# A change to a kernel

A Trainium2 kernel in raw Bass. Each change is traced through the code before it is run; then its result is given, and at the end why.

## The inputs

From the reference program:

~~~python
kernel_name = 'mk_gnn_resnorm_d4_gnn_r8_3fb17f'
~~~

The reference program's inputs, by name, type and shape:

~~~text
x: float32 [6250, 64]
src: int32 [206250]
dst: int32 [206250]
edge_attr_64: float32 [206250, 64]
L0_gnn_M_W: float32 [64, 128]
L0_gnn_M_b: float32 [64]
L0_gnn_U_W: float32 [64, 128]
L0_gnn_U_b: float32 [64]
L1_gnn_W1: float32 [64, 32]
L1_gnn_b1: float32 [32]
L1_gnn_W2: float32 [32, 64]
L1_gnn_b2: float32 [64]
L2_gnn_W_node: float32 [64, 64]
L2_gnn_W_edge: float32 [64, 64]
L2_gnn_attn_query: float32 [4, 16]
L2_gnn_attn_key: float32 [4, 16]
L2_gnn_attn_edge: float32 [4, 16]
L2_gnn_bias: float32 [64]
L3_gnn_W1: float32 [64, 64]
L3_gnn_b1: float32 [64]
L3_gnn_gamma1: float32 [64]
L3_gnn_beta1: float32 [64]
L3_gnn_W2: float32 [64, 64]
L3_gnn_b2: float32 [64]
L3_gnn_gamma2: float32 [64]
L3_gnn_beta2: float32 [64]
~~~

## The kernel

This version passes the check below. Parts that the changes do not touch are left out, as marked.

~~~python
import concourse.bass as bass
from concourse import mybir
from contextlib import ExitStack
F32 = mybir.dt.float32
BF16 = mybir.dt.bfloat16
F8 = mybir.dt.float8e4
I32 = mybir.dt.int32
ALU = mybir.AluOpType
ACT = mybir.ActivationFunctionType
AX = mybir.AxisListType.X
P = 125
D = 64
HEADS = 4
# ... lines 14 to 16 left out
BANK = 512
U = 22
BUFS = 3
# ... lines 20 to 42 stand in the diff
        def sb(name, shape, dt=F32):
            return ctx.enter_context(nc.sbuf_tensor(name, shape, dt))
        sems = {}
        def S(name):
            if name not in sems:
                sems[name] = ctx.enter_context(nc.semaphore(name))
            return sems[name]
# ... lines 50 to 56 stand in the diff
        query_table = dram("query_table", [N, HEADS])
        query_start = dram("query_start", [E + N, HEADS])
        srcI = sb("srcI", [P, J + BUFS * U], I32)
        keep = sb("keep", [P, J])
        edge_logit = sb("edge_logit", [P, J, HEADS])
        big = sb("big", [P, J * HEADS])
        spare = sb("spare", [128, N])
        cross_sel = spare[0:P, :]
        X = sb("X", [P, B, D])
        Tflat = sb("Tflat", [P, B * (D + 2 * HEADS)])
        Zflat = sb("Zflat", [P, B * (ROW2 + HEADS)])
        tmpf = sb("tmpf", [P, B * (ROW2 + HEADS + 1)])
# ... lines 69 to 78 left out
        ident = sb("ident", [128, 128])
        ones = sb("ones", [P, P])
        tri = sb("tri", [P, P])
        iotaP = sb("iotaP", [P, P], BF16)
# ... lines 83 to 87 left out
        WE = sb("WE", [128, 2 * (D + HEADS)])
# ... lines 89 to 101 left out
        nt = sb("nt", [P, 4, D])
        endI = sb("endI", [P, B], I32)
        startnI = sb("startnI", [P, B], I32)
        startI = sb("startI", [P, B], I32)
        firstI = sb("firstI", [P, 2], I32)
        nextI = sb("nextI", [P, 2], I32)
# ... lines 108 to 119 stand in the diff
        flagI = sb("flagI", [P, 1], I32)
        rs_in = sb("rs_in", [P, D])
        rs_out = sb("rs_out", [P, D])
        w0 = sb("w0", [P, HEADS])
        mrun = sb("mrun", [P, HEADS, U + 1])
# ... lines 125 to 132 stand in the diff
        hotP, hotB = [], []
        for n in range(2):
            hotP.append(big[:, o:o + HC * P // 2].bitcast(BF16).rearrange("p (j n) -> p j n", j=HC))
            o += HC * P // 2
            hotB.append(big[:, o:o + HC * B // 2].bitcast(BF16).rearrange("p (j n) -> p j n", j=HC))
            o += HC * B // 2
        assert o <= J * HEADS and HC % 2 == 0 and HSTEPS % 2 == 0
        XZ = big[:, 0:B * 2 * D].rearrange("p (b f) -> p b f", b=B)
        query = big[:, :].rearrange("p (j h) -> p j h", h=HEADS)
        dstI = Zflat[:, 0:J].bitcast(I32)
        JH = HIST_CHUNKS * HSTEPS * HC
# ... lines 144 to 157 stand in the diff
        def pairs_of_bytes(t):
            return t.bitcast(BF16)[:, 0:B * P // 2]
        def parts3(w):
            return big[:, 0:B * 3 * w // 2].bitcast(BF16).rearrange("p (b t f) -> p b t f", b=B, t=3)
        ps = ctx.enter_context(nc.psum_tensor("ps", [128, 8, BANK], F32))
# ... lines 163 to 199 left out
            us = LINEARS[name][0]
            return [us[i:i + GROUP] for i in range(0, len(us), GROUP)]
        BIASES = ("L0_gnn_M_b", "L0_gnn_U_b", "L1_gnn_b1", "L1_gnn_b2", "L2_gnn_bias", "L3_gnn_b1", "L3_gnn_gamma1",
# ... lines 203 to 209 stand in the diff
        block = ctx.enter_context(nc.Block())
        @block.sync
        def _(sp):
            dense = [None]
            def load(dst, src, sem="loaded"):
                sp.dma_start(dst, src).then_inc(S(sem), 16)
# ... lines 216 to 219 left out
            sp.wait_ge(S("zeroed"), 1)
# ... lines 221 to 223 left out
            for h in range(2):
                lo, hi = D * h, D * h + D
# ... lines 226 to 239 left out
            for m, name in enumerate(("edge", "key", "query")):
                row = a[f"L2_gnn_attn_{name}"].rearrange("(a h) d -> a (h d)", a=1)
                load(attn[:, m, :], row.to_broadcast([128, D]), "loaded_w")
            for m, name in enumerate(BIASES):
                v = a[name].rearrange("(a n) -> a n", a=1)
                w = v.shape[1]
                load(bias[:, m, 0:w], v.to_broadcast([P, w]), "loaded_w")
# ... lines 247 to 253 stand in the diff
            def gcn_loads(r, src):
                with sp.If(dense[0] == 1):
                    sp.wait_ge(S("parts_ready"), seq(r) + 1)
                    with sp.Fori(0, B // ABUFS) as i:
                        for k in range(ABUFS):
                            sp.wait_ge(S("a_used"), i * ABUFS + (seq(r) * B + k + 1))
                            sp.dma_start(pairs_of_bytes(abuf_space[k]),
                                         adjacency[bass.ds(i * ABUFS + k, 1), :, :].rearrange("a p n -> (a p) n")).then_inc(S(f"a{k}"), 16)
# ... lines 262 to 265 left out
            def load_edges(i, k):
                sp.wait_ge(S("xt_turned"), (i * BUFS + k) * 2 + 2)
                sp.dma_start(chunk3(xe[k % BUFS], D), edges[:, bass.ds(i * (BUFS * U) + k * U, U), :]).then_inc(S(f"xe{k % BUFS}"), 16)
            with sp.Fori(0, HIST_CHUNKS // BUFS) as i:
                for k in range(BUFS):
                    load_edges(i, k)
            load_edges(HIST_CHUNKS // BUFS, 0)
# ... lines 273 to 296 stand in the diff
            gcn_loads(1, T32)
            gcn_loads(2, T32)
            sp.wait_ge(S("table_ready"), 2)
            sp.dma_start(tables[3].rearrange("(b p) f -> p b f", p=P), T72[:, :, 0:ROW2]).then_inc(S("table"), 16)
            sp.dma_start(query_table.rearrange("(b p) f -> p b f", p=P), T72[:, :, ROW2:ROW2 + HEADS]).then_inc(S("query_table"), 16)
            sp.dma_start(query_start[0:E, :].rearrange("(p j) h -> p (j h)", p=P), big[:, :]).then_inc(S("query_zero"), 16)
            sp.wait_ge(S("query_put"), 16 * B)
            sp.dma_start(big[:, :], query_start[0:E, :].rearrange("(p j) h -> p (j h)", p=P)).then_inc(S("query_back"), 16)
            gcn_loads(4, T64)
            gcn_loads(5, T64)
            sp.wait_ge(S("result"), 1)
            sp.dma_start(out.rearrange("(b p) f -> p b f", p=P), X[:, :, :]).then_inc(S("out"), 16)
            sp.wait_ge(S("out"), 16)
        @block.gpsimd
        def _(g):
            g.memset(ident[:, :], 0.0).then_inc(S("pool_const"), 1)
            g.memset(ones[:, :], 1.0).then_inc(S("pool_const"), 1)
            g.iota(iotaP[:, :], pattern=[[1, P]], base=0, channel_multiplier=0, allow_small_or_imprecise_dtypes=True).then_inc(S("pool_const"), 1)
# ... lines 315 to 324 stand in the diff
                            pattern=[[1, P]], channel_multiplier=-1).then_inc(S("pool_const"), 1)
            g.affine_select(out=tri_incl[:, :], in_=ones[:, :], compare_op=ALU.is_ge, fill=0.0, base=0,
                            pattern=[[1, P]], channel_multiplier=-1).then_inc(S("pool_const"), 1)
            g.affine_select(out=shift4[:, :], in_=shift4[:, :], compare_op=ALU.not_equal, fill=1.0, base=1 - WIN,
                            pattern=[[-1, P]], channel_multiplier=1).then_inc(S("pool_const"), 1)
            def gather(dst, table, index, sem):
                g.indirect_dma_start(out=dst, out_offset=None, in_=table,
                                     in_offset=bass.IndirectOffsetOnAxis(ap=index, axis=0)).then_inc(sem, 16)
            def edge_pass(r):
# ... lines 334 to 345 stand in the diff
                g.wait_ge(S("ends_ready"), 1)
                g.wait_ge(PS("z_free", r), seq(r) + 1)
                for b in range(B):
                    gather(v3(Zflat, w)[:, b, :], sums[r], endI[:, b:b + 1], PS("nodes_gathered", r))
            for r in range(6):
                if r == 3:
                    g.wait_ge(S("query_zero"), 16)
                    for b in range(B):
                        g.indirect_dma_start(out=query_start, out_offset=bass.IndirectOffsetOnAxis(ap=startI[:, b:b + 1], axis=0),
                                             in_=T72[:, b, ROW2:ROW2 + HEADS], in_offset=None).then_inc(S("query_put"), 16)
# ... lines 356 to 364 left out
                if r == 0:
                    g.wait_ge(S("spare_free"), 1)
                    g.iota(cross_sel[:, :], pattern=[[1, N]], base=0, channel_multiplier=0,
                           allow_small_or_imprecise_dtypes=True).then_inc(S("cross_iota"), 1)
# ... lines 369 to 371 left out
        def _(pe):
            def linear(name):
                _, w, ncol = LINEARS[name]
                gs, base = groups(name), group_base[name]
                pe.wait_ge(S("in_" + name), 1)
                def turn(n):
# ... lines 378 to 380 left out
                    for i, u in enumerate(gs[n]):
                        last = pe.transpose(ps[:, q % 2, i * P:(i + 1) * P], u, ident[0:P, 0:P])
                    last.then_inc(S("lin_turned"), 1)
                turn(0)
                for n in range(len(gs)):
# ... lines 386 to 391 left out
                    for i in range(len(gs[n])):
                        last = pe.matmul(ps[0:P, 2 + q % 2, i * ncol:(i + 1) * ncol], lin_in[q % 2][:, i, :], w[:, 0:ncol],
                                         start=True, stop=True)
                    last.then_inc(S("lin_done"), 1)
            def crossing(r, rhs):
# ... lines 397 to 399 left out
                for b in range(B):
                    last = pe.matmul(ps[0:P, b // per, (b % per) * w:(b % per + 1) * w], cross_sel[:, b * P:(b + 1) * P], rhs,
                                     start=True, stop=True)
                last.then_inc(PS("cross_out", r), 1)
            def gcn_products(r, rhs):
                w = PASSW[r]
                with pe.If(dense == 1):
                    pe.wait_ge(S("parts_ready"), seq(r) + 1)
                    with pe.Fori(0, B // ABUFS) as i:
                        for k in range(ABUFS):
                            pe.wait_ge(S(f"a{k}"), (i + (seq(r) * (B // ABUFS) + 1)) * 16)
                            pe.wait_ge(S("a_taken"), i * ABUFS + (seq(r) * B + k + 1))
                            pe.sem_inc(S("a_begun"), 1)
                            for b in range(B):
                                last = pe.matmul(ps[0:P, k, 0:3 * w], abuf[k][:, b, :],
                                                 parts3(w)[:, b, :, :].rearrange("p t f -> p (t f)"), start=(b == 0), stop=(b == B - 1))
                            last.then_inc(S("a_used"), 1)
                with pe.Else():
                    crossing(r, rhs)
            def column_sums(n):
# ... lines 420 to 426 stand in the diff
            linear("message")
            pe.wait_ge(S("hist_zero"), 1)
            pe.matmul(ps[0:P, 7, 0:B], hotP[0][:, 0, :], hotB[0][:, 0, :], start=True, stop=False, skip_group_check=True).then_inc(S("hist_begun"), 1)
            pe.sem_inc(S("hot_used"), 2)
            pe.sem_inc(S("xt_turned"), 2 * BUFS)
            pe.sem_inc(S("a_used"), ABUFS)
            def turn_edges(i, k, h):
# ... lines 434 to 437 left out
                for u in HALVES[h]:
                    v = u - HALVES[h][0]
                    last = pe.transpose(ps[:, v // 4, (v % 4) * P:(v % 4 + 1) * P], xe[k % BUFS][:, u * 2 * D:(u + 1) * 2 * D], ident[0:P, 0:P])
                last.then_inc(S("xt_turned"), 1)
            def edge_products(i, k, h):
# ... lines 443 to 445 left out
                for u in HALVES[h]:
                    v = u - HALVES[h][0]
                    last = pe.matmul(ps[0:P, 2 + v // 3, (v % 3) * 136:(v % 3 + 1) * 136], xT[:, u, :], WE[:, :], start=True, stop=True)
                last.then_inc(S("edge_done"), 1)
            def hist(i, k, parts):
                for part in parts:
                    pe.wait_ge(S("hot_ready"), (i * BUFS + k) * HSTEPS + (part + 1))
                    for j in range(HC):
                        last = pe.matmul(ps[0:P, 7, 0:B], hotP[part % 2][:, j, :], hotB[part % 2][:, j, :], start=False, stop=False, skip_group_check=True)
# ... lines 455 to 462 stand in the diff
                    bank = pair_bank(w // 2)
                    hb = winhot[w % 4]
                    for c in range(2):
                        last = pe.matmul(ps[0:P, bank, WIN * B * (w % 2):WIN * B * (w % 2 + 1)],
# ... lines 467 to 474 stand in the diff
                        turn_edges(i, k, 1)
                        side(i, k, SIDE[side is windows][0])
                        edge_products(i, k, 1)
                        turn_edges(i, k + 1, 0)
                        side(i, k, SIDE[side is windows][1])
                        side(i, k, SIDE[side is windows][2])
# ... lines 481 to 487 left out
            pe.wait_ge(S("xt_copied"), 2 * CHUNKS + 2)
# ... lines 489 to 499 left out
            for m in range(6):
                last = pe.matmul(ps[0:P, m // 4, (m % 4) * P:(m % 4 + 1) * P], ones[:, :], v3(tmpf, P, 6)[:, m, :],
                                 start=True, stop=True)
            last.then_inc(S("diag_out"), 1)
# ... lines 504 to 513 left out
        def _(act):
            def linear(name):
                base = group_base[name]
# ... lines 517 to 524 left out
            def root(w=B):
                root_n[0] += 1
                act.wait_ge(S("root_in"), root_n[0])
                act.activation(rs_out[:, 0:w], rs_in[:, 0:w], ACT.Sqrt).then_inc(S("root_out"), 1)
            def expand(r, c, w):
                act.wait_ge(PS("keepc_ready", r), c + (seq(r) * CHUNKS + 1))
                act.copy(run3(factor, w)[:, :, 1:U + 1],
                         keepc[:, :].unsqueeze(1).to_broadcast([P, w, U])).then_inc(PS("factor_ready", r), 1)
            def store_rows(r, i, k, w):
                c = i * BUFS + k
                c1 = c + (seq(r) * CHUNKS + 1)
                act.wait_ge(PS("scanned", r), c1)
                act.wait_ge(PS("stored", r), c1 * 16)
                full = sums[r].shape[1]
                v = chunk3(rows, full)
                if full > w:
                    act.copy(v[:, :, w:full], mrun[:, :, 1:U + 1].rearrange("p h j -> p j h")).then_inc(S("rows_max"), 1)
                    act.wait_ge(S("rows_max"), c + 1)
                act.copy(v[:, :, 0:w], run3(runs, w)[:, :, 1:U + 1].rearrange("p f j -> p j f")).then_inc(PS("rows_ready", r), 1)
                act.wait_ge(PS("rows_ready", r), c + (seq(r) * CHUNKS + 2))
                act.dma_start(rowsof(r, i, k), v).then_inc(PS("stored", r), 16)
            for suffix in ("", "_gcn"):
                act.sem_inc(S("stored" + suffix), 16)
                act.sem_inc(S("rows_ready" + suffix), 1)
            for k in range(BUFS):
                act.sem_inc(S(f"block_stored{k}"), 16)
            act.sem_inc(S("win_copied"), 3)
            act.sem_inc(S("xt_copied"), 1)
            linear("message")
            def copy_turned(i, k, h):
                q = (i * BUFS + k) * 2 + h
                act.wait_ge(S("xt_turned"), q + (2 * BUFS + 1))
                act.wait_ge(S("edge_done"), q + 1)
                n, at = len(HALVES[h]), HALVES[h][0]
                act.copy(xT[:, at:at + 4, :], ps[:, 0, 0:4 * P].rearrange("p (u n) -> p u n", n=P))
                act.copy(xT[:, at + 4:at + n, :], ps[:, 1, 0:(n - 4) * P].rearrange("p (u n) -> p u n", n=P)).then_inc(S("xt_copied"), 1)
            def relu(i, k):
                v = run3(values, D)[:, :, 1:U + 1]
# ... lines 563 to 571 stand in the diff
                    act.sem_inc(S("copy_begun"), 1)
                    act.copy(ablock[k][:, :, 2 * p * WIN:(2 * p + n) * WIN].rearrange("p b (w d) -> p w d b", w=n),
                             ps[0:P, pair_bank(p), 0:n * WIN * B].rearrange("p (w d b) -> p w d b", w=n, d=WIN),
                             saturate=False).then_inc(S("win_copied"), 1)
# ... lines 576 to 596 stand in the diff
                    copy_windows(i, k, WIN_PAIRS[0])
                    check_counts(i, k, 0)
                    copy_windows(i, k, WIN_PAIRS[1])
                    copy_turned(i, k + 1, 0)
                    relu(i, k)
# ... lines 602 to 608 stand in the diff
            dense = act.value_load(flagI[0:1, 0:1], min_val=0, max_val=1)
            act.wait_ge(S("x_fixed"), 1)
            act.copy(XZ[:, :, 0:D], X[:, :, :]).then_inc(S("xz_x"), 1)
            linear("update")
            root()
# ... lines 614 to 623 left out
            with act.Fori(0, ITER) as i:
                for k in range(BUFS):
                    c = i * BUFS + k
                    act.wait_ge(S("expo_in"), c + 1)
                    act.activation(expo[:, :, :, :], expo[:, :, :, :], ACT.Exp).then_inc(S("expo_out"), 1)
                    act.wait_ge(S("expo_out"), c + 1)
                    act.copy(run3(factor, ROW2).rearrange("p (h e) j -> p h e j", h=HEADS)[:, :, :, 1:U + 1],
                             expo[:, 0, :, :].unsqueeze(2).to_broadcast([P, HEADS, AW, U])).then_inc(S("factor_ready"), 1)
# ... lines 632 to 635 left out
            act.activation(Tflat[:, 0:2 * B * HEADS], Tflat[:, 0:2 * B * HEADS], ACT.Exp).then_inc(S("nexp_out"), 1)
# ... lines 637 to 647 left out
        def _(dve):
            done = [0]
            def do(ins):
                done[0] += 1
                ins.then_inc(S("dve"), 1)
                dve.wait_ge(S("dve"), done[0])
            def tell(name, n=1):
                dve.sem_inc(S(name), n)
            TT, TS, STT, CP = dve.tensor_tensor, dve.tensor_scalar, dve.scalar_tensor_tensor, dve.tensor_copy
# ... lines 657 to 669 left out
            dve.wait_ge(S("loaded_idx"), 64)
            do(CP(srcI[:, J:J + BUFS * U], srcI[:, 0:BUFS * U]))
            do(CP(dstF, dstI))
# ... lines 673 to 700 stand in the diff
                lo, hi = D * h, D * h + D
                do(CP(WE[lo:hi, 68 * h:68 * h + D], ps[lo:hi, 1, lo:hi]))
            do(CP(WU[:, :], ps[:, 2, 0:D]))
            for m, (w, t, at, step) in enumerate(((w_edge2, WE, D, 68), (w_node2, WN, D, 72), (w_node2, WN, D + HEADS, 72))):
                do(TT(wtmp[:, :], w[:, :], attn[:, m, :], ALU.mult))
                for h in range(2):
                    lo, hi = D * h, D * h + D
# ... lines 708 to 712 left out
            dve.wait_ge(S("records"), 32)
# ... lines 714 to 747 left out
            def copy_keep(r, i, k):
                TS(keepc[:, :], keep[:, bass.ds(i * (BUFS * U) + k * U, U)], 1.0, None, ALU.mult).then_inc(PS("keepc_ready", r), 1)
            def first_indices():
                for k in range(BUFS):
                    CP(idx[k][:, :], srcI[:, k * U:(k + 1) * U]).then_inc(S("idx_ready"), 1)
                dve.wait_ge(S("idx_ready"), BUFS)
            def next_indices(r, i, k):
                TS(idx[k][:, :], srcI[:, bass.ds(i * (BUFS * U) + (BUFS + k) * U, U)], 1, None, ALU.mult).then_inc(PS("idx_ready", r), 1)
            def scan(r, c, w):
# ... lines 757 to 762 left out
                CP(run3(values, w)[:, :, 0:1], run3(runs, w)[:, :, U:U + 1]).then_inc(PS("carried", r), 1)
                dve.wait_ge(PS("carried", r), gc)
            def finish_sums(r):
                w, n0 = PASSW[r], seq(r) + 1
                dve.wait_ge(PS("rows_ready", r), n0 * CHUNKS + 1)
# ... lines 768 to 776 left out
            def gcn_sums(r, table):
                w, z, n0 = PASSW[r], v3(Zflat, PASSW[r]), seq(r)
                tell("z_free_gcn")
                before = done[0]
                with dve.If(dense[0] == 1):
# ... lines 782 to 787 left out
                    with dve.Fori(0, B // ABUFS) as i:
                        for k in range(ABUFS):
# ... lines 790 to 792 left out
                            part = rows[:, k * D:k * D + w]
                            dve.tensor_reduce(part, ps[0:P, k, 0:3 * w].rearrange("p (t f) -> p f t", t=3), AX, ALU.add).then_inc(S("a_taken"), 1)
                            dve.wait_ge(S("a_taken"), n + (ABUFS + 1))
                            at = bass.ds(i * ABUFS + k, 1)
                            TT(z[:, at, :].rearrange("p a f -> p (a f)"), part, table[:, at, :].rearrange("p a f -> p (a f)"), ALU.add).then_inc(S("z_summed"), 1)
                    dve.wait_ge(S("z_summed"), (n0 + 1) * B + ABUFS)
                    dve.sem_inc(S("dve"), BRANCH - (done[0] - before))
                done[0] = before
                with dve.Else():
# ... lines 802 to 804 left out
                    with dve.Fori(0, ITER) as i:
                        for k in range(BUFS):
                            c = i * BUFS + k
                            copy_keep(r, i, k)
                            dve.wait_ge(PS(f"gathered{k}", r), (i + (n0 * ITER + 1)) * (16 * U))
                            CP(run3(values, w)[:, :, 1:U + 1], chunk3(gath[k], w).rearrange("p j f -> p f j")).then_inc(PS("values_ready", r), 1)
                            dve.wait_ge(PS("values_ready", r), c + (n0 * CHUNKS + 1))
# ... lines 812 to 815 left out
                    dve.sem_inc(S("dve"), BRANCH - (done[0] - before))
# ... lines 817 to 824 left out
            do(dve.memset(check_bias, -float(MAX_COUNT)))
            tell("checked")
            first_indices()
# ... lines 828 to 834 stand in the diff
            def take_edges(i, k, h):
                q = (i * BUFS + k) * 2 + h
                cols = i * (BUFS * U) + k * U
# ... lines 838 to 845 left out
                for bank, at, n in banks:
                    v = ps[0:P, bank, 0:n * 68].rearrange("p (j f) -> p f j", j=n)
                    last = TT(run3(values, D)[:, :, 1 + at:1 + at + n], g3[:, at:at + n, :].rearrange("p j f -> p f j"), v[:, 0:D, :], ALU.add)
                last.then_inc(S("edge_taken"), 1)
                dve.wait_ge(S("edge_taken"), q + 2)
            def hist(i, k, parts):
                for part in parts:
                    n = (i * BUFS + k) * HSTEPS + part
                    dve.wait_ge(S("hot_used"), n + 1)
                    at = bass.ds((i * BUFS + k) * (HSTEPS * HC) + part * HC, HC)
                    TT(hotP[part % 2], pnode[:, at].unsqueeze(2).to_broadcast([P, HC, P]),
# ... lines 857 to 884 stand in the diff
                        steps = SIDE[side is windows]
                        if side is windows:
                            window_keys(i, k)
                        copy_keep(0, i, k)
                        side(i, k, steps[0])
                        take_edges(i, k, 0)
                        side(i, k, steps[1])
                        take_edges(i, k, 1)
# ... lines 893 to 906 stand in the diff
                dve.wait_ge(S("cum_out"), 1)
                tot, before_block, first = nt[:, 0, 0:B], nt[:, 1, 0:B], nt[:, 2, 0:B]
                do(CP(tot, ps[0:P, 7, 128:128 + B]))
                do(dve.tensor_tensor_scan(before_block, ones[:, 0:B], tot, 0.0, ALU.mult, ALU.add))
                do(TT(before_block, before_block, tot, ALU.subtract))
# ... lines 912 to 922 stand in the diff
                tell("ends_ready")
                do(TS(mask[:, :], deg[:, :], 1.0, None, ALU.min))
                do(TT(first, first, mask[:, :], ALU.mult))
                do(TS(tot, mask[:, :], -1.0, 1.0, ALU.mult, ALU.add))
                do(TS(before_block, node_no[:, :], float(E), None, ALU.add))
                do(TT(tot, tot, before_block, ALU.mult))
# ... lines 929 to 932 left out
            dve.wait_ge(S("win_copied"), ABLOCKS * PAIRS_W + 3)
            for k in range(BUFS):
                dve.wait_ge(S(f"block_stored{k}"), 16 * (ABLOCKS // BUFS + 1))
            dve.wait_ge(S("win_done"), ABLOCKS * WINS + 4)
# ... lines 937 to 982 left out
            with dve.Fori(0, ITER) as i:
                for k in range(BUFS):
# ... lines 985 to 991 left out
                    dve.wait_ge(S(f"gathered{k}"), (i + (ITER + 1)) * (16 * U))
# ... lines 993 to 996 left out
                    dve.wait_ge(S("rows_ready"), c + (CHUNKS + 1))
# ... lines 998 to 1001 left out
                    TT(expo[:, 1, :, :], logitT[:, :, :], mrun[:, :, 1:U + 1], ALU.subtract).then_inc(S("expo_in"), 1)
# ... lines 1003 to 1016 left out
                    dve.wait_ge(S("rows_ready"), c + (CHUNKS + 2))
# ... lines 1018 to 1123 left out
~~~

## The check

Each version is built for the chip and then run in the instruction-level simulator with its race detector on. The run must end, and the outputs must be finite and agree with the reference within bounds. A version can fail by a data race, a semaphore race, a deadlock, NaN or inf, wrong values, a read of memory that it has not written, or a refusal by the build. The simulator fills memory that was never written with NaN and refuses most reads of bytes that still belong to an earlier tile. The race detector takes semaphore waits and drains, with what follows from them, as order. Queue order serves between TensorE's matmuls and transposes, except in the row-tile case below; on another engine it does not order a compute instruction's write after an earlier compute instruction's read, whatever the distance. It also counts as data races, when nothing orders them, two engines on one PSUM bank and 32-partition quadrant, reads included; two matmuls from different row tiles of one tiling mode into one bank and quadrant; and two Pool instructions in which different Q7 cores both read or both write the same 16 partitions, the cores being counted from each operand's start partition. A wait on an engine's compute instruction covers its earlier compute instructions. Most reads of SBUF or PSUM bytes last written under another tensor's name are refused, padding included.

## Change 1, to the kernel above

~~~diff
--- before.py
+++ after.py
@@ -20,23 +20,26 @@
 PAIRS = U // 2
 EPS = 1e-5
 WIN = 5
-WIN_EDGES = 256
+STEP = 25
+WIN_EDGES = 2 * P
 WINS = P // WIN
 MAX_COUNT = 15
 ABUFS = 5
-HIST_CHUNKS = 24
+HIST_CHUNKS = 21
+FIRST_BLOCK = 24
 FLAG_AT = 0.5
-HC = 12
-HSTEPS = 6
+HC = 10
+HSTEPS = 8
 AW = HD + 1
 ROW2 = HEADS * AW
 def gnn_kernel(nc, a, out):
     N, E = a["x"].shape[0], a["src"].shape[0]
     B, J = N // P, E // P
     CHUNKS = J // U
+    WGROUPS = N // (WIN * P)
     ITER = CHUNKS // BUFS
-    ABLOCKS = CHUNKS - HIST_CHUNKS
-    assert ABLOCKS >= B and HIST_CHUNKS % BUFS == 0 and HIST_CHUNKS * HSTEPS * HC >= J and WINS * WIN == P
+    ABLOCKS = CHUNKS - FIRST_BLOCK
+    assert ABLOCKS >= B and HIST_CHUNKS % BUFS == 0 and FIRST_BLOCK % BUFS == 0 and HIST_CHUNKS * HSTEPS * HC >= J and WINS * WIN == P
     assert B * P == N and J * P == E and CHUNKS * U == J and ITER * BUFS == CHUNKS
     ctx = ExitStack()
     with ctx:
@@ -50,7 +53,12 @@
         def dram(name, shape):
             return nc.dram_tensor(name, shape, F32, kind="Internal").ap()
         adjacency = nc.dram_tensor("adjacency", [ABLOCKS, P, B * P // 2], BF16, kind="Internal").ap()
-        records = dram("records", [E + WIN_EDGES, 2])
+        SEGS = P // STEP
+        WROWS = E // P * SEGS + 2 * SEGS
+        FILLERS = (WROWS // SEGS + 1) * P - STEP - E
+        assert SEGS * STEP == P and FILLERS % SEGS == 0
+        records = dram("records", [E + FILLERS, 2])
+        wide_records = dram("wide_records", [WROWS, 2 * P])
         start_node = nc.dram_tensor("start_node", [N, 1], I32, kind="Internal").ap()
         tables = [dram(f"table{r}", [N, w]) for r, w in enumerate((D, 32, 32, ROW2, D, D))]
         sums = [dram(f"sums{r}", [E, w]) for r, w in enumerate((D, 32, 32, ROW2 + HEADS, D, D))]
@@ -108,12 +116,11 @@
         edge_ends = sb("edge_ends", [P, 4])
         tri_incl = sb("tri_incl", [P, P])
         shift4 = sb("shift4", [P, P])
-        iotaW = sb("iotaW", [128, WIN * B], BF16)
-        iotaP128 = sb("iotaP128", [128, P], BF16)
-        win_off = sb("win_off", [128, WINS])
-        rec_all = sb("rec_all", [128, BUFS * WINS * 4])
-        rec = [rec_all[:, k * WINS * 4:(k + 1) * WINS * 4].rearrange("p (w c v) -> p w c v", w=WINS, c=2) for k in range(BUFS)]
-        key = sb("key", [128, WINS, 2])
+        iotaW = sb("iotaW", [P, WIN * B], BF16)
+        win_off = sb("win_off", [P, P])
+        winI = sb("winI", [P, 2, WGROUPS], I32)
+        key = sb("key", [P, WINS, 4])
+        small_tiles = sb("small_tiles", [P, 2 * HEADS * U + ROW2 + HEADS + 1])
         checks = sb("checks", [P, 16])
         check_max, check_bias = checks[:, 0:3], checks[:, 15:16]
         check_parts = [checks[:, 3 + 3 * k:6 + 3 * k] for k in range(BUFS)]
@@ -125,8 +132,8 @@
         logit = tri_incl[:, 0:U * HEADS].rearrange("p (j h) -> p j h", h=HEADS)
         keepn = tri_incl[:, U * HEADS:U * HEADS + U]
         logitT = shift4[:, 0:U * HEADS].rearrange("p (h j) -> p h j", h=HEADS)
-        expo = rec_all[0:P, 0:2 * HEADS * U].rearrange("p (t h j) -> p t h j", t=2, h=HEADS)
-        bnd = rec_all[0:P, 2 * HEADS * U:2 * HEADS * U + ROW2 + HEADS + 1]
+        expo = small_tiles[:, 0:2 * HEADS * U].rearrange("p (t h j) -> p t h j", t=2, h=HEADS)
+        bnd = small_tiles[:, 2 * HEADS * U:2 * HEADS * U + ROW2 + HEADS + 1]
         bmax = sb("bmax", [P, 3, HEADS])
         xe = [big[:, k * U * D:(k + 1) * U * D] for k in range(BUFS)]
         o = BUFS * U * D
@@ -144,14 +151,18 @@
         dstF = Zflat[:, JH:JH + J]
         node_half = Zflat[:, 0:JH].bitcast(BF16)
         pnode, bnode = node_half[:, 0:JH], node_half[:, JH:2 * JH]
-        starts = Zflat[0:1, 0:ABLOCKS * WINS].bitcast(I32)
+        RAW = 4 * P
+        raw = [t[:, n * RAW:(n + 1) * RAW].rearrange("p (c j v) -> p c j v", c=2, j=P)
+               for t, count in ((Tflat, 7), (tmpf, WGROUPS - 7)) for n in range(count)]
+        raw_flat = [t[:, n * RAW:(n + 1) * RAW] for t, count in ((Tflat, 7), (tmpf, WGROUPS - 7)) for n in range(count)]
+        keys = Zflat[:, 0:ABLOCKS * WINS * 2].bitcast(BF16)
         edge_rec = Tflat[:, 0:2 * J].rearrange("p (j v) -> p j v", v=2)
         AB4 = B * P // 4 + 1
         ablock_space = [spare[0:P, n * AB4:(n + 1) * AB4] for n in range(BUFS)]
         ablock = [t.bitcast(F8)[:, 0:B * P].rearrange("p (b d) -> p b d", b=B) for t in ablock_space]
         junk = tmpf[:, 0:AB4].bitcast(F8)[:, 0:B * P].rearrange("p (b d) -> p b d", b=B)
         WK = WIN * B + P
-        winhot = [spare[:, 3 * AB4 + n * WK:3 * AB4 + (n + 1) * WK].bitcast(BF16) for n in range(4)]
+        winhot = [spare[0:P, 3 * AB4 + n * WK:3 * AB4 + (n + 1) * WK].bitcast(BF16) for n in range(4)]
         assert BUFS * AB4 + 4 * WK <= N
         abuf_space = [values[:, 0:AB4], factor[:, 0:AB4], runs[:, 0:AB4], gath_all[:, 0:AB4], gath_all[:, AB4:2 * AB4]]
         abuf = [t.bitcast(F8)[:, 0:B * P].rearrange("p (b d) -> p b d", b=B) for t in abuf_space]
@@ -203,7 +214,7 @@
                   "L3_gnn_beta1", "L3_gnn_b2", "L3_gnn_gamma2", "L3_gnn_beta2")
         W_LOADS = 18 + 4 + len(BIASES)
         HALVES = (range(0, 6), range(6, PAIRS))
-        SIDE = ((range(0, 2), range(2, 4), range(4, HSTEPS)), (range(0, 8), range(8, 16), range(16, WINS)))
+        SIDE = ((range(0, 3), range(3, 6), range(6, HSTEPS)), (range(0, 8), range(8, 16), range(16, WINS)))
         PAIRS_W = (WINS + 1) // 2
         def pair_bank(p):
             return 7 if p == PAIRS_W - 1 else 4 + p % 3
@@ -247,7 +258,8 @@
             assert n + 4 + len(BIASES) == W_LOADS
             sp.wait_ge(S("records_ready"), 1)
             load(records[0:E, :].rearrange("(p j) v -> p j v", p=P), edge_rec, "records")
-            load(records[E:E + WIN_EDGES, :].rearrange("(p c) v -> p c v", c=2), key[:, 0:2, :], "records")
+            load(records[E:E + FILLERS, :].rearrange("(p c) v -> p c v", c=SEGS),
+                 key[0:FILLERS // SEGS, 0:SEGS, 0:2], "records")
             def store_table(r, src):
                 sp.wait_ge(PS("table_ready", r), seq(r) + 1)
                 sp.dma_start(tables[r].rearrange("(b p) f -> p b f", p=P), src).then_inc(PS("table", r), 16)
@@ -273,24 +285,13 @@
             sp.wait_ge(S("starts_ready"), 1)
             sp.dma_start(start_node.rearrange("(b p) a -> p b a", p=P), startnI[:, :].unsqueeze(2), allow_slow_non_contiguous=True).then_inc(S("starts_put"), 16)
             sp.wait_ge(S("starts_put"), 16)
-            sp.dma_start(starts[:, 0:N // WIN].unsqueeze(2), start_node.rearrange("(w d) a -> a w d", d=WIN)[:, :, 0:1],
+            sp.dma_start(winI[:, 0, :].unsqueeze(2), start_node.rearrange("(g p d) a -> p g (d a)", g=WGROUPS, p=P)[:, :, 0:1],
                          allow_slow_non_contiguous=True).then_inc(S("starts_back"), 16)
-            sp.wait_ge(S("starts_back"), 16)
-            def load_records(i, k):
-                sp.wait_ge(S("rec_used"), i * BUFS + (k + 1 - HIST_CHUNKS))
-                for w in range(WINS):
-                    at = (i * BUFS - (HIST_CHUNKS - k)) * WINS + w
-                    first = sp.value_load(starts[0:1, bass.ds(at, 1)], min_val=0, max_val=E)
-                    sp.dma_start(rec[k][:, w, :, :].rearrange("p c v -> p (c v)"),
-                                 records[bass.ds(first, WIN_EDGES), :].rearrange("(p c) v -> p (c v)", c=2)).then_inc(S(f"rec{k}"), 16)
             with sp.Fori(HIST_CHUNKS // BUFS, ITER - 1) as i:
                 for k in range(BUFS):
-                    load_records(i, k)
                     load_edges(i, k + 1)
-            for k in range(BUFS):
-                load_records(ITER - 1, k)
-                if k + 1 < BUFS:
-                    load_edges(ITER - 1, k + 1)
+            for k in range(1, BUFS):
+                load_edges(ITER - 1, k)
             sp.sem_inc(S("xe0"), 16)
             sp.wait_ge(S("flag_ready"), 1)
             dense[0] = sp.value_load(flagI[0:1, 0:1], min_val=0, max_val=1)
@@ -315,10 +316,9 @@
             g.iota(iotaB[:, :], pattern=[[1, B]], base=0, channel_multiplier=0, allow_small_or_imprecise_dtypes=True).then_inc(S("pool_const"), 1)
             g.iota(node_no[:, :], pattern=[[P, B]], base=0, channel_multiplier=1, allow_small_or_imprecise_dtypes=True).then_inc(S("pool_const"), 1)
             g.iota(iotaW[:, :], pattern=[[1, WIN * B]], base=0, channel_multiplier=0, allow_small_or_imprecise_dtypes=True).then_inc(S("pool_const"), 1)
-            g.iota(iotaP128[:, :], pattern=[[1, P]], base=0, channel_multiplier=0, allow_small_or_imprecise_dtypes=True).then_inc(S("pool_const"), 1)
-            g.iota(win_off[:, :], pattern=[[WIN * B, WINS]], base=0, channel_multiplier=0, allow_small_or_imprecise_dtypes=True).then_inc(S("pool_const"), 1)
+            g.iota(win_off[:, :], pattern=[[WIN * B, P]], base=0, channel_multiplier=0, allow_small_or_imprecise_dtypes=True).then_inc(S("pool_const"), 1)
             g.memset(shift4[:, :], 0.0).then_inc(S("pool_const"), 1)
-            g.wait_ge(S("pool_const"), 9)
+            g.wait_ge(S("pool_const"), 8)
             g.affine_select(out=ident[:, :], in_=ident[:, :], compare_op=ALU.not_equal, fill=1.0, base=0,
                             pattern=[[-1, 128]], channel_multiplier=1).then_inc(S("pool_const"), 1)
             g.affine_select(out=tri[:, :], in_=ones[:, :], compare_op=ALU.is_gt, fill=0.0, base=0,
@@ -334,12 +334,25 @@
                 w = PASSW[r]
                 r0 = seq(r) * CHUNKS
                 g.wait_ge(PS("table", r), 16 * (seq(r) + 1))
-                with g.Fori(0, ITER) as i:
+                for lo, hi in ((0, FIRST_BLOCK // BUFS), (FIRST_BLOCK // BUFS, ITER)) if r == 0 else ((0, ITER),):
+                    if lo:
+                        gather_windows()
+                    gather_chunks(r, w, r0, lo, hi)
+            def gather_chunks(r, w, r0, lo, hi):
+                with g.Fori(lo, hi) as i:
                     for k in range(BUFS):
                         g.wait_ge(PS("idx_ready", r), i * BUFS + (r0 + k + 1))
                         g.sem_inc(S("gather_begun"), 1)
                         for j in range(U):
                             gather(chunk3(gath[k], w)[:, j, :], tables[r], idx[k][:, j:j + 1], PS(f"gathered{k}", r))
+            def gather_windows():
+                g.wait_ge(S("starts_back"), 16)
+                g.tensor_scalar(winI[:, 1, :], winI[:, 0, :], SEGS, None, ALU.add).then_inc(S("win_index"), 1)
+                g.wait_ge(S("win_index"), 1)
+                g.wait_ge(S("wide_records"), 16 * SEGS)
+                for n in range(WGROUPS):
+                    for c in range(2):
+                        gather(raw_flat[n][:, c * 2 * P:(c + 1) * 2 * P], wide_records, winI[:, c, n:n + 1], S("windows_gathered"))
             def node_gather(r):
                 w = sums[r].shape[1]
                 g.wait_ge(PS("stored", r), 16 * (CHUNKS * (seq(r) + 1) + 1))
@@ -420,7 +433,7 @@
                 pe.wait_ge(S("colsum_in"), n + 1)
                 pe.matmul(ps[0:P, 7, 0:D], ones[:, :], nt[:, 0, :], start=True, stop=True).then_inc(S("colsum_out"), 1)
             pe.wait_ge(S("loaded_w"), 16 * W_LOADS)
-            pe.wait_ge(S("pool_const"), 13)
+            pe.wait_ge(S("pool_const"), 12)
             pe.transpose(ps[:, 0, 0:128], srcG[:, :], ident[:, :])
             pe.transpose(ps[:, 1, 0:128], srcE[:, :], ident[:, :])
             pe.transpose(ps[:, 2, 0:D], srcU[:, :], ident[0:D, 0:D]).then_inc(S("w_turned"), 1)
@@ -455,8 +468,8 @@
                     last.then_inc(S("hot_used"), 1)
             def windows(i, k, ws):
                 for w in ws:
-                    at = (i * BUFS - (HIST_CHUNKS - k)) * WINS + w
-                    pair = (i * BUFS - (HIST_CHUNKS - k)) * PAIRS_W + w // 2
+                    at = (i * BUFS - (FIRST_BLOCK - k)) * WINS + w
+                    pair = (i * BUFS - (FIRST_BLOCK - k)) * PAIRS_W + w // 2
                     pe.wait_ge(S("winhot"), at + 1)
                     if w % 2 == 0:
                         pe.wait_ge(S("win_copied"), pair + 1)
@@ -467,8 +480,20 @@
                                          hb[:, 2 * WIN * B + c * P:2 * WIN * B + (c + 1) * P],
                                          hb[:, c * WIN * B:(c + 1) * WIN * B], start=(c == 0), stop=(c == 1))
                     last.then_inc(S("win_done"), 1)
+            def no_side(i, k, part):
+                pass
+            def turn_windows():
+                pe.wait_ge(S("windows_gathered"), 16 * 2 * WGROUPS)
+                for n in range(WGROUPS):
+                    if n >= 3:
+                        pe.wait_ge(S("keys_taken"), n - 2)
+                    for m in range(4):
+                        last = pe.transpose(ps[0:P, 4 + n % 3, m * P:(m + 1) * P], raw[n][:, m // 2, :, m % 2], ident[0:P, 0:P])
+                    last.then_inc(S("windows_turned"), 1)
             turn_edges(0, 0, 0)
-            for lo, hi, side in ((0, HIST_CHUNKS // BUFS, hist), (HIST_CHUNKS // BUFS, ITER, windows)):
+            for lo, hi, side in ((0, HIST_CHUNKS // BUFS, hist), (HIST_CHUNKS // BUFS, FIRST_BLOCK // BUFS, no_side), (FIRST_BLOCK // BUFS, ITER, windows)):
+                if side is windows:
+                    turn_windows()
                 with pe.Fori(lo, hi) as i:
                     for k in range(BUFS):
                         edge_products(i, k, 0)
@@ -563,9 +588,9 @@
                 act.wait_ge(S("edge_taken"), (i * BUFS + k) * 2 + 3)
                 act.activation(v, v, ACT.Relu).then_inc(S("messages_ready"), 1)
             def copy_windows(i, k, pairs):
-                at = (i * BUFS - (HIST_CHUNKS - k)) * WINS
+                at = (i * BUFS - (FIRST_BLOCK - k)) * WINS
                 if 0 in pairs:
-                    act.wait_ge(S(f"block_stored{k}"), (i - (HIST_CHUNKS // BUFS - 1)) * 16)
+                    act.wait_ge(S(f"block_stored{k}"), (i - (FIRST_BLOCK // BUFS - 1)) * 16)
                 for p in pairs:
                     n = min(2, WINS - 2 * p)
                     act.wait_ge(S("win_done"), at + (2 * p + n + 4))
@@ -576,21 +601,27 @@
             def check_counts(i, k, part):
                 pairs = WIN_PAIRS[part]
                 lo, hi = pairs[0] * 2 * WIN, min((pairs[-1] + 1) * 2, WINS) * WIN
-                act.wait_ge(S("win_copied"), (i * BUFS - (HIST_CHUNKS - k)) * PAIRS_W + (pairs[-1] + 1 + 3))
+                act.wait_ge(S("win_copied"), (i * BUFS - (FIRST_BLOCK - k)) * PAIRS_W + (pairs[-1] + 1 + 3))
                 act.sem_inc(S("copy_begun"), 1)
                 return act.activation(junk[:, :, lo:hi], ablock[k][:, :, lo:hi], ACT.Relu, bias=check_bias,
                                       accum_out=check_parts[k][:, part:part + 1], saturate=False)
             WIN_PAIRS = (range(0, 4), range(4, 8), range(8, PAIRS_W))
+            act.wait_ge(S("records"), 32)
+            for n in range(SEGS):
+                act.dma_start(wide_records.rearrange("(m s) f -> m s f", s=SEGS)[:, n, :],
+                              records[n * STEP:n * STEP + WROWS // SEGS * P, :].rearrange("(m j) v -> m (j v)", j=P)).then_inc(S("wide_records"), 16)
             copy_turned(0, 0, 0)
-            with act.Fori(0, HIST_CHUNKS // BUFS) as i:
-                for k in range(BUFS):
-                    copy_turned(i, k, 1)
-                    expand(0, i * BUFS + k, D)
-                    copy_turned(i, k + 1, 0)
-                    relu(i, k)
-                    store_rows(0, i, k, D)
-            root()
-            with act.Fori(HIST_CHUNKS // BUFS, ITER) as i:
+            for lo, hi in ((0, HIST_CHUNKS // BUFS), (HIST_CHUNKS // BUFS, FIRST_BLOCK // BUFS)):
+                if lo:
+                    root()
+                with act.Fori(lo, hi) as i:
+                    for k in range(BUFS):
+                        copy_turned(i, k, 1)
+                        expand(0, i * BUFS + k, D)
+                        copy_turned(i, k + 1, 0)
+                        relu(i, k)
+                        store_rows(0, i, k, D)
+            with act.Fori(FIRST_BLOCK // BUFS, ITER) as i:
                 for k in range(BUFS):
                     copy_turned(i, k, 1)
                     expand(0, i * BUFS + k, D)
@@ -602,7 +633,7 @@
                     check_counts(i, k, 1)
                     copy_windows(i, k, WIN_PAIRS[2])
                     check_counts(i, k, 2).then_inc(S("checked"), 1)
-                    act.dma_start(adjacency[bass.ds(i * BUFS - (HIST_CHUNKS - k), 1), :, :].rearrange("a p n -> (a p) n"),
+                    act.dma_start(adjacency[bass.ds(i * BUFS - (FIRST_BLOCK - k), 1), :, :].rearrange("a p n -> (a p) n"),
                                   pairs_of_bytes(ablock_space[k])).then_inc(S(f"block_stored{k}"), 16)
                     store_rows(0, i, k, D)
             act.wait_ge(S("flag_ready"), 1)
@@ -673,28 +704,28 @@
             do(TT(keep[:, 1:J], dstF[:, 1:J], dstF[:, 0:J - 1], ALU.is_equal))
             q, rest, off = (spare[0:P, n * J:(n + 1) * J] for n in range(3))
             qI, srcF = tmpf[:, 0:J].bitcast(I32), tmpf[:, J:2 * J]
-            def divide(t, quotient, remainder):
-                do(TS(qI, t, 1.0 / P, -0.496, ALU.mult, ALU.add))
+            def divide(t, quotient, remainder, by, q, qI, rest, off):
+                do(TS(qI, t, 1.0 / by, -0.5 + 0.5 / by, ALU.mult, ALU.add))
                 do(CP(q, qI))
-                do(STT(rest, q, -float(P), t, ALU.mult, ALU.add))
+                do(STT(rest, q, -float(by), t, ALU.mult, ALU.add))
                 do(TS(off, rest, 0.0, None, ALU.is_lt))
                 do(TT(q, q, off, ALU.subtract))
-                do(STT(rest, off, float(P), rest, ALU.mult, ALU.add))
-                do(TS(off, rest, float(P), None, ALU.is_ge))
+                do(STT(rest, off, float(by), rest, ALU.mult, ALU.add))
+                do(TS(off, rest, float(by), None, ALU.is_ge))
                 do(TT(quotient, q, off, ALU.add))
-                do(STT(remainder, off, -float(P), rest, ALU.mult, ALU.add))
+                do(STT(remainder, off, -float(by), rest, ALU.mult, ALU.add))
             do(CP(srcF, srcI[:, 0:J]))
-            divide(srcF, srcF, edge_rec[:, :, 1])
+            divide(srcF, srcF, edge_rec[:, :, 1], P, q, qI, rest, off)
             do(STT(edge_rec[:, :, 0], dstF, float(B), srcF, ALU.mult, ALU.add))
-            do(dve.memset(key[:, 0:2, :], -1.0))
+            do(dve.memset(key[:, :, :], -1.0))
             tell("records_ready")
             do(dve.memset(pnode[:, J:JH], -1.0))
             do(dve.memset(bnode[:, J:JH], -1.0))
-            divide(dstF, bnode[:, 0:J], pnode[:, 0:J])
+            divide(dstF, bnode[:, 0:J], pnode[:, 0:J], P, q, qI, rest, off)
             do(CP(edge_ends[:, 0:1], dstF[:, J - 1:J]))
             do(CP(edge_ends[:, 1:2], nextI[:, 0:1]))
             do(TT(edge_ends[:, 2:3], edge_ends[:, 0:1], edge_ends[:, 1:2], ALU.is_equal))
-            dve.wait_ge(S("pool_const"), 13)
+            dve.wait_ge(S("pool_const"), 12)
             dve.wait_ge(S("w_turned"), 1)
             do(CP(WG[:, :], ps[:, 0, 0:128]))
             for h in range(2):
@@ -828,7 +859,6 @@
             tell("edge_taken")
             tell("edge_done", 2)
             tell("win_done", 4)
-            tell("rec_used", BUFS)
             tell("idx_ready_gcn", BUFS)
             tell("a_taken", ABUFS)
             tell("z_summed", ABUFS)
@@ -857,28 +887,39 @@
                        iotaP[:, :].unsqueeze(1).to_broadcast([P, HC, P]), ALU.is_equal)
                     TT(hotB[part % 2], bnode[:, at].unsqueeze(2).to_broadcast([P, HC, B]),
                        iotaB[:, :].unsqueeze(1).to_broadcast([P, HC, B]), ALU.is_equal).then_inc(S("hot_ready"), 1)
+            def take_keys():
+                do(dve.memset(keys[:, N // WIN * 4:], -1.0))
+                for n in range(WGROUPS):
+                    dve.wait_ge(S("windows_turned"), n + 1)
+                    turned = ps[0:P, 4 + n % 3, 0:4 * P].rearrange("p (c v w) -> p w c v", c=2, v=2)
+                    k4 = keys[:, n * 4 * P:(n + 1) * 4 * P].rearrange("p (w c v) -> p w c v", c=2, v=2)
+                    CP(k4[:, :, :, 1], turned[:, :, :, 1])
+                    STT(k4[:, :, :, 0], turned[:, :, :, 0], -float(n * P * WIN * B), win_off[:, :].unsqueeze(2).to_broadcast([P, P, 2]),
+                        ALU.add, ALU.subtract).then_inc(S("keys_taken"), 1)
+                dve.wait_ge(S("keys_taken"), WGROUPS)
             def window_keys(i, k):
-                n = i * BUFS - (HIST_CHUNKS - k)
-                dve.wait_ge(S(f"rec{k}"), (i - (HIST_CHUNKS // BUFS - 1)) * (16 * WINS))
-                TT(key[:, :, :], rec[k][:, :, :, 0], win_off[:, :].unsqueeze(2).to_broadcast([128, WINS, 2]), ALU.subtract).then_inc(S("keys_ready"), 1)
-                dve.wait_ge(S("keys_ready"), n * 2 + 1)
-                TS(win_off[:, :], win_off[:, :], float(P * B), None, ALU.add).then_inc(S("keys_ready"), 1)
-                dve.wait_ge(S("keys_ready"), n * 2 + 2)
+                n = i * BUFS - (FIRST_BLOCK - k)
+                TS(key[:, :, :].rearrange("p w c -> p (w c)"), keys[:, bass.ds(n * (WINS * 4), WINS * 4)], 1.0, None, ALU.mult).then_inc(S("keys_ready"), 1)
+                dve.wait_ge(S("keys_ready"), n + 1)
             def windows(i, k, ws):
                 for w in ws:
-                    at = (i * BUFS - (HIST_CHUNKS - k)) * WINS + w
+                    at = (i * BUFS - (FIRST_BLOCK - k)) * WINS + w
                     dve.wait_ge(S("win_done"), at + (4 if w == 0 else 1))
                     hb = winhot[w % 4]
                     for c in range(2):
-                        TS(hb[:, c * WIN * B:(c + 1) * WIN * B], iotaW[:, :], key[:, w, c:c + 1], None, ALU.is_equal)
-                        last = TS(hb[:, 2 * WIN * B + c * P:2 * WIN * B + (c + 1) * P], iotaP128[:, :], rec[k][:, w, c, 1:2], None, ALU.is_equal)
+                        TS(hb[:, c * WIN * B:(c + 1) * WIN * B], iotaW[:, :], key[:, w, 2 * c:2 * c + 1], None, ALU.is_equal)
+                        last = TS(hb[:, 2 * WIN * B + c * P:2 * WIN * B + (c + 1) * P], iotaP[:, :], key[:, w, 2 * c + 1:2 * c + 2], None, ALU.is_equal)
                     last.then_inc(S("winhot"), 1)
             def keep_checks(n, k):
                 dve.wait_ge(S("checked"), n + 1)
                 TT(check_max, check_max, check_parts[k], ALU.max).then_inc(S("check_kept"), 1)
                 dve.wait_ge(S("check_kept"), n + 1)
             dve.wait_ge(S("hist_begun"), 1)
-            for lo, hi, side in ((0, HIST_CHUNKS // BUFS, hist), (HIST_CHUNKS // BUFS, ITER, windows)):
+            def no_side(i, k, part):
+                pass
+            for lo, hi, side in ((0, HIST_CHUNKS // BUFS, hist), (HIST_CHUNKS // BUFS, FIRST_BLOCK // BUFS, no_side), (FIRST_BLOCK // BUFS, ITER, windows)):
+                if side is windows:
+                    take_keys()
                 with dve.Fori(lo, hi) as i:
                     for k in range(BUFS):
                         c = i * BUFS + k
@@ -893,14 +934,11 @@
                         next_indices(0, i, k)
                         side(i, k, steps[2])
                         if side is windows:
-                            n = c - HIST_CHUNKS
-                            dve.wait_ge(S("winhot"), n * WINS + WINS)
-                            dve.sem_inc(S("rec_used"), 1)
-                            keep_checks(n, k - 1)
+                            keep_checks(c - FIRST_BLOCK, k - 1)
                         dve.wait_ge(S("messages_ready"), c + 1)
                         scan(0, c, D)
-                if side is windows:
-                    break
+                if side is not hist:
+                    continue
                 dve.wait_ge(S("hot_used"), HIST_CHUNKS * HSTEPS + 2)
                 do(CP(deg[:, :], ps[0:P, 7, 0:B]))
                 tell("cum_in")
@@ -912,11 +950,13 @@
                 do(TT(cum[:, :], ps[0:P, 7, 64:64 + B], before_block, ALU.add))
                 tell("cum_in")
                 do(TT(first, cum[:, :], deg[:, :], ALU.subtract))
-                do(CP(startnI[:, :], first))
-                do(dve.memset(starts, E))
+                before = rs_in[:, 0:B]
+                divide(first, tot, before, STEP, nt[:, 3, 0:B], startnI[:, :], before, rs_out[:, 0:B])
+                do(CP(startnI[:, :], tot))
                 tell("starts_ready")
                 dve.wait_ge(S("cum_out"), 2)
                 do(TT(tot, ps[0:P, 7, 192:192 + B], first, ALU.subtract))
+                do(TT(tot, tot, before, ALU.add))
                 do(TS(tot, tot, float(WIN_EDGES), None, ALU.is_gt))
                 do(dve.tensor_reduce(checks[:, 0:1], tot, AX, ALU.max))
                 do(TS(endI[:, :], cum[:, :], -1.0, 0.0, ALU.add, ALU.max))
~~~

### Trace

1. The hunks in order.
 - Constants: `HC` 10, `HSTEPS` 8, `HIST_CHUNKS` 21, `FIRST_BLOCK` 24, `WIN_EDGES` 250.
 - DRAM: `records` is resized and `wide_records` added.
 - SBUF: `iotaP128` and `rec_all` go; `winI` and `small_tiles` are new; `win_off` and `key` are reshaped. `raw` lies over Tflat/tmpf, `keys` over Zflat, and winhot has 125 rows.
 - SP: the filler load changes, the starts load fills `winI`, and `load_records` is removed.
 - Pool: one iota fewer, edge pass 0 split, `gather_windows` added.
 - PE: `turn_windows` in banks 4-6 and `no_side`.
 - ACT: five wide copies, `root()` moved.
 - DVE: general `divide`, `take_keys`, new `window_keys`, `rec_used` removed, `break` becomes `continue`.

2. Sizes. The old assert 1728 >= J, the new one 1680 >= J, J a multiple of 66 and blocks >= B fit J=1650, CHUNKS=75, B=50, N=6250, E=206250. Then ITER=25, ABLOCKS=51 and WGROUPS=10.
 - Hot tiles: 4224 + 2*(625+250) = 5974 <= 6600.
 - Zflat: 1680+1650 = 3330 <= 3600; keys take 2550 floats.
 - Tflat: 7*500 = 3500 <= 3600. tmpf: 3*500 = 1500 of 3650.
 - spare: 3*1563+4*375 = 6189 <= 6250.
 - SBUF grows by about 226 bytes per partition; the total cannot be formed from the printed lines.

3. Does every wide row have written bytes? WROWS = 8250+10 = 8260 and FILLERS = 1653*125-25-206250 = 350, so `records` has 206600 rows. Copy n=4 reads 100..206600, the exact end. Fillers come from `key[0:70, 0:5, 0:2]`, memset to -1 before `records_ready`. The five copies write rows m*5+n, m<1652, so all 8260. ACT first does `act.wait_ge(S("records"), 32)`, covering both loads. Pool waits for 80, the full total of five DMAs. The Trainium skill's DMA page says only the full increment means that the data landed, and that is what is waited for.

4. Are the indices in range and right? `divide(first, tot, before, STEP, ...)` gives first//25 in tot and the remainder in rs_in. The bias -0.5+0.5/25 and both corrections leave an exact quotient. `first` itself is preserved for the later start computation. The largest index is 8250, plus SEGS 8255 < 8260. Row r begins at record 25r and row r+5 at 25r+125, so 250 records are contiguous. The flag adds `before` to the window count and compares with 250. The start load puts window g*125+p at `winI[p,0,g]`, matching group n. The Pool add is waited through `win_index` before the DMAs read the index.

5. Who else holds Tflat and tmpf when the gathers write? edge_rec was read by the record load, ordered through `records` and `wide_records`. A round-0 table store is ordered by the `table` wait at the head of `edge_pass`. DVE's use of tmpf in the early divide precedes `starts_ready`, and each `do` waits. ACT's junk write to tmpf comes after `win_done` of new windows, later in PE order than the raw transposes. No unordered pair appears.

6. PE `turn_windows`: it waits for 320 = 16*2*10. Group 0 goes to bank 4, columns 0..500 of 512; 1 to bank 5; 2 to bank 6. Group 3 waits `keys_taken` 1, group 9 waits 7, the last user of the same bank. DVE waits `windows_turned` n+1, and the STT carrying the increment also covers the earlier CP. The first window matmul waits `winhot`, issued only after DVE has seen `keys_taken` 10. Banks 4-6 have no printed user in the chunks before.

7. Values. The slice m//2, m%2 matches `(c v w)`. For n=9 the STT subtracts 281250 and then up to 31000, exact in fp32. A window key lies in 0..249, exact in bf16. Outside keys are below 0 or at least 250, and rounding to bf16 does not bring them inside. Source remainders are at most 124. `keys` past 5000 is set to -1 for windows 1250..1274; block 50 reads 5000..5100. The STT has one PSUM and one SBUF tensor input, which is legal.

8. Does `keys` overwrite live data in Zflat? pnode and bnode are last read by the hist TTs. `hot_used` at 170 means PE consumed tiles signalled by `hot_ready`, so those reads are finished. edge_ends took its copy from dstF before. The old `starts` no longer exists.

9. Removed wait: `dve.wait_ge(S("winhot"), n * WINS + WINS)` had ordered reads of `key` before the next block's write. Is that write now loose? Window 24 waits for win_done at+1, which proves only windows 0..20. `checked` n+1 includes the initial one, so it proves only the previous block. But keep_checks then issues `TT(...).then_inc(S("check_kept"), 1)` and waits n+1. That DVE instruction stands after all key reads, so its completion covers them. The new write is ordered. After it, `keys_ready` n+1 orders the readers: 1 in block 0, 26 in block 25, 51 last.

10. Progress. SP loads chunk 21, then 22..72 in Fori(7,24), then 73 and 74. Pool reaches gather_windows after chunk 23, whose index exists after DVE chunk 20. SP can supply starts then, so PE, DVE and Pool form no cycle. ACT takes root after chunk 20, where DVE does the cumulative work. Chunk 24's edge load needs xt_turned 50, real 44, reached after chunk 21.

11. Counts and scratch. pool_const is 8 before the selects and 12 after. block_stored ends at 16*18. PE's cumulative lines are left out and not in the diff; how they treat `no_side` cannot be seen. rs_in, rs_out and nt[:,3] are written before `cum_out` 2, while the printed reader of the second product uses `cum`-based data; ACT's root waits for root_in.

12. The printed lines close every suspicion. The riskiest access is the overwrite of `key` after the lost winhot wait, closed by the `check_kept` wait; next is reuse of banks 4-6, closed by `keys_taken`. The residual risk lies in left-out lines and the SBUF total. The forecast is a pass.

Verdict before the run: it passes the check (chance of passing: 84 in 100).

### Result

The version failed with a semaphore race.

~~~text
SemaphoreRace: PE (I-11532) waits for semaphore $109 xe0 >= 400, which can be met by SP (I-201) (incremented it to 400) and also by SP (I-208) (incremented it to 416): on hardware the wait may pass after either.
~~~

## Trying a fix

PE waits for xe0 >= 400, which is 25 loads of 16: chunks 0, 3, ..., 72. The wait likely stands in the left-out head of `turn_edges` for chunk 72. `sp.sem_inc(S("xe0"), 16)` raises xe0 to 416 for the turn past the last chunk, and counts towards 400 if it lands before the load completes. SP's last load, chunk 74, waits `xt_turned` 150; less the opening 6 that is 144, both halves of chunks 0..71, so PE may still be at the 400 wait. The removed `load_records` had ordered the increment through `rec_used`. A repair can place it after PE's waits on chunk 72: `xt_turned` 2*75+2 = 152 proves both halves turned, whichever half waits. No other printed SP increment feeds xe0 to xe2 outside a load.

~~~diff
--- before.py
+++ after.py
@@ -293,4 +293,5 @@
             for k in range(1, BUFS):
                 load_edges(ITER - 1, k)
+            sp.wait_ge(S("xt_turned"), 2 * CHUNKS + 2)
             sp.sem_inc(S("xe0"), 16)
             sp.wait_ge(S("flag_ready"), 1)
~~~

The increment to 416 now follows PE's transposes of chunk 72, hence its wait for 400. PE reaches 152 before it needs 416: only the turn after chunk 74 asks for that, and chunks 73 and 74 are already issued, so no cycle arises. No memory or semaphore is added. The remaining risk is a second fault hidden by this one, such as another order that `rec_used` supplied or a left-out reader of moved scratch. Chance of passing: 84 in 100.

The patched version passed the check.

The run confirms that the added wait removes the race and that no second fault shows in the simulator; the patched version was not run on a chip. It cures the fault: PE's 400 wait is passed before the increment. That the wait stands in the left-out head of `turn_edges` is a guess, which the try marks as likely. If it stands in the first half, 151 would do. The change is kept whole; the extra half only holds SP at a point from which it goes on to wait for `flag_ready`.

## Why change 1 failed

An increment that a wait does not count is safe after that wait, or after the increments it counts; here it followed neither. In the passing kernel `load_records(ITER - 1, 2)` waited for `rec_used` 51, which proved windows up to 20 of block 47 done; PE issues that block's windows from 8 on after `turn_edges(i, k + 1, 0)`, the first turn of chunk 72, where the left-out wait for 400 likely stands. The Trainium skill's DMA page says only the full count means landed data; a foreign 16 breaks that, so PE on a chip could transpose stale edges (not run).

The trace in hindsight. Step 10 followed SP through "then 73 and 74" and stopped one line short of `sp.sem_inc(S("xe0"), 16)`. It asked only whether SP makes progress, assuming that an increment kept from the passing code was still ordered. Step 9 traced one removed wait, `winhot`, but no step asked what `sp.wait_ge(S("rec_used"), ...)` inside the removed `load_records` had ordered on SP.

The printed `load_edges` wait, `(i * BUFS + k) * 2 + 2`, set against `pe.sem_inc(S("xt_turned"), 2 * BUFS)`, was enough to show that the increment could overtake the load of chunk 72.

Step 12's claim that the printed lines close every suspicion is therefore false. The recounts of the window margin in step 9, the key ranges in step 7 and the 226 bytes in step 2 hold.

To carry over. When waits are removed from a queue, alone or with the work that they guarded, recheck each increment that remains behind them. For every wait that does not count that increment, find the order that puts the increment after the wait, or after the increments that the wait counts. A DMA's full count comes when its data has landed, not when it is issued.
